# Two-layer graph neural network with gathered edges, segment maximum and normalised MLPs

A Trainium2 kernel in raw Bass, and a series of changes to it. Each change is traced through the code, then its result is given.

Nodes are processed in units of 512 rows and edges in groups of 512, each cut into four tiles of 128. The SP queue loads and stores node rows and spills tables to DRAM, while the Pool queue gathers edge rows by index in three streams and at the end scatters finished rows into `out`. TensorE does transposes and products into PSUM, ScalarE does ReLUs, copies, sums of squares and roots, and VectorE does statistics, reciprocals, scaling and index arithmetic. Counting semaphores order the engines; buffers rotate over two or four slots, and the DMAs repeated per unit or group have a completion semaphore per slot. On the Pool queue, `issued_pair` waits on `s_issued` after every second indirect DMA.

## The inputs

The reference program's inputs, by name, type and shape:

~~~text
x: float32 [100000, 128]
src: int32 [25000]
dst: int32 [25000]
L0_gnn_W1: float32 [256, 128]
L0_gnn_b1: float32 [128]
L0_gnn_W2: float32 [128, 128]
L0_gnn_b2: float32 [128]
L1_gnn_W1: float32 [128, 128]
L1_gnn_b1: float32 [128]
L1_gnn_W2: float32 [128, 128]
L1_gnn_b2: float32 [128]
L1_gnn_Wres: float32 [128, 128]
L1_gnn_bres: float32 [128]
~~~

## The kernel

This version passes the check below. Parts that the changes do not touch are left out, as marked.

~~~python
from contextlib import ExitStack
import concourse.bass as bass
from concourse import mybir
FP32 = mybir.dt.float32
BF16 = mybir.dt.bfloat16
FP16 = mybir.dt.float16
I32 = mybir.dt.int32
ALU = mybir.AluOpType
ACT = mybir.ActivationFunctionType
AX = mybir.AxisListType
P = 128
EPS = 1e-5
TILES = 4
ROWS = TILES * P
SLOTS = 4
BIG = 1 << 21
LOWEST = -3.0e38
PART = 512
def gnn_program(nc, x, src, dst, e_w1, e_b1, e_w2, e_b2, w1, b1, w2, b2, wres, bres, out):
    N, D = x.shape
    E = src.shape[0]
    UNITS = -(-N // ROWS)
    BODIES = UNITS // SLOTS
    assert UNITS == BODIES * SLOTS and N % 32 == 0
    GROUPS = -(-E // ROWS)
    OF_PARITY = [len(range(q, GROUPS, 2)) for q in range(2)]
    ETILES = GROUPS * TILES
    FULL = E // P
    REST = E - FULL * P
    STEPS = GROUPS + 3
    HEAD = 8
    FIRST_A = HEAD + STEPS
    BORDER = FIRST_A + GROUPS // 2
    FIRST_B = BORDER + SLOTS
    FIRST_C = FIRST_B + STEPS
    SRC_FIRST = GROUPS - 7
    LAST = BODIES - 1
    assert FIRST_C + SLOTS < UNITS and D == P and N <= PART * PART
    ctx = ExitStack()
    with ctx:
        def sb(name, shape, dt=FP32):
            return ctx.enter_context(nc.sbuf_tensor(name, shape, dt))
        def ps(name):
            return ctx.enter_context(nc.psum_tensor(name, [P, ROWS], FP32))
        def sem(name):
            return ctx.enter_context(nc.semaphore(name))
        def sems(name, n):
            return [sem(f"{name}{i}") for i in range(n)]
        x1e_table = nc.dram_tensor("x1e_table", [2 * GROUPS * ROWS, D], FP32, kind="Internal").ap()
        x1eT_spill = nc.dram_tensor("x1eT_spill", [P, GROUPS * ROWS], FP32, kind="Internal").ap()
        src_dram = nc.dram_tensor("src_dram", [ETILES, P], FP32, kind="Internal").ap()
        mask_dram = nc.dram_tensor("mask_dram", [2, ETILES, P], BF16, kind="Internal").ap()
        ident = sb("ident", [P, P])
        center = sb("center", [P, P])
        raw = sb("raw", [P, 6, P])
        W1A, W1B, EW2, W1R, W2R, RES = range(6)
        wd = sb("wd", [P, P])
        wc1 = sb("wc1", [P, P])
        wc2 = sb("wc2", [P, P])
        wcr = sb("wcr", [P, P])
        wtmp = sb("wtmp", [P, 3, P])
        bias_cols = sb("bias_cols", [P, 3])
        brow = sb("brow", [P, 3, P])
        bsum = sb("bsum", [P, 2])
        eps_col = sb("eps_col", [P, 1])
        shared = sb("shared", [P, 6, ROWS])
        index_rows = shared[:, :, :].rearrange("p n d -> p (n d)")[:, 0:20 * P]
        index_rows = index_rows.rearrange("p (a n h e) -> p a n h e", a=2, n=5, h=2)
        idx_in = index_rows[:, 0].bitcast(I32)
        idx_f = index_rows[:, 1]
        same = sb("same", [P, 2, P])
        mask_rows = sb("mask_rows", [P, 2, 2, P], BF16)
        idx = sb("idx", [P, 4, 2 * P], I32)
        WHOLE = E // ROWS
        assert WHOLE % SLOTS == 0
        last_dst = sb("last_dst", [1, WHOLE], I32)
        stores_16 = sb("stores_16", [1, WHOLE], I32)
        x_in = sb("x_in", [P, SLOTS, ROWS])
        x1 = sb("x1", [P, 2, ROWS])
        xT = sb("xT", [P, SLOTS, ROWS])
        hT = sb("hT", [P, 2, ROWS])
        o_rows = sb("o_rows", [P, SLOTS, ROWS])
        bn_a = sb("bn_a", [P, 2, TILES, 6])
        mv = sb("mv", [P, SLOTS, 3 * TILES, 2])
        sd = sb("sd", [P, SLOTS, 3 * TILES])
        rs = sb("rs", [P, SLOTS, 3 * TILES])
        junk = sb("junk", [P, 2, ROWS])
        edge_rows = sb("edge_rows", [P, ETILES * P])
        xd_rows = sb("xd_rows", [P, SLOTS, ROWS])
        xsT = sb("xsT", [P, 2, ROWS])
        xdT = sb("xdT", [P, 2, ROWS])
        ehT = sb("ehT", [P, 2, ROWS])
        x1eT = sb("x1eT", [P, 2, ROWS])
        scanT, zT, x1e_rows = shared[:, 0:2, :], shared[:, 2:4, :], shared[:, 4:6, :]
        mask = sb("mask", [P, 2, ROWS], BF16)
        bn_z = sb("bn_z", [P, TILES, 6])
        bn_x = sb("bn_x", [P, 2, TILES, 6])
        mv_e = sb("mv_e", [P, 2, 2 * TILES, 2])
        sd_e = sb("sd_e", [P, 2, 2 * TILES])
        rs_e = sb("rs_e", [P, 2, 2 * TILES])
        zsT_sum = scanT
        sumT = xsT
        eh2T = ehT
        src_bc = sb("src_bc", [P, SLOTS, ROWS])
        steps = shared[:, 2:6, :].bitcast(FP16).rearrange("p n (h d) -> p n h d", h=2)
        match = sb("match", [P, 2, ROWS], FP16)
        deltas = sb("deltas", [P, 2, 2, P], FP16)
        first = sb("first", [P, 2])
        place_w = sb("place_w", [P, 4], FP16)
        row_number = sb("row_number", [P, 1], I32)
        src_value, valid = ehT[:, 0, 0:2 * P], ehT[:, 0, 2 * P:4 * P]
        int_parts = ehT[:, 1, :].bitcast(I32).rearrange("p (a n) -> p a n", a=2)
        parts = x1eT[:, 0, :].rearrange("p (a n) -> p a n", a=2)
        parts_above = x1eT[:, 1, :].rearrange("p (a n) -> p a n", a=2)
        places = shared[:, 0, 0:2 * ETILES].rearrange("p (n c) -> p n c", c=2)
        own_row, to_match = shared[:, 1, 0:ETILES], shared[:, 1, ETILES:2 * ETILES]
        psT = ps("psT")
        psH = ps("psH")
        psY = [ps("psY0"), ps("psY1")]
        psE = [ps(f"psE{i}") for i in range(4)]
        s_w = sem("weights_loaded")
        s_i = sem("indices_loaded")
        s_is = sem("src_indices_loaded")
        s_iz = sem("index_pads_written")
        s_last = sem("last_dst_loaded")
        s_c = sem("constants_built")
        s_turn = sem("scatter_turn")
        s_c2 = sem("center_built")
        s_dv = sem("setup_vector_steps")
        s_pe = sem("setup_tensor_steps")
        s_mst = sem("masks_stored")
        s_srcst = sem("src_values_stored")
        s_above = sem("parts_above_loaded")
        s_deltas = sem("deltas_built")
        s_place = sem("places_ready")
        s_rown = sem("row_numbers_written")
        s_issued = sem("descriptors_written")
        s_own = sem("own_rows_written")
        src_loaded = sems("src_loaded", SLOTS)
        steps_done = sem("steps_done")
        cand_done = sem("cand_done")
        match_done = sem("match_done")
        pos_done = sem("pos_done")
        places_done = sem("places_done")
        x_loaded = sems("x_loaded", SLOTS)
        stored = sems("stored", SLOTS)
        bn1_done = sem("bn1_done")
        var1_done = sem("var1_done")
        x1_done = sem("x1_done")
        t_done = sem("t_done")
        xT_done = sem("xT_done")
        w1_done = sem("w1_done")
        hT_done = sem("hT_done")
        y_done = sem("y_done")
        var2_done = sem("var2_done")
        std_done = sem("std_done")
        rstd_done = sem("rstd_done")
        o_done = sem("o_done")
        src_gathered = sems("src_gathered", SLOTS)
        dst_gathered = sems("dst_gathered", SLOTS)
        mask_loaded = sems("mask_loaded", 2)
        tx_done = sem("tx_done")
        xsT_done = sem("xsT_done")
        xdT_done = sem("xdT_done")
        eh_done = sem("eh_done")
        ehT_done = sem("ehT_done")
# ... lines 167 to 190 left out
        ye_done = sem("ye_done")
        vary_done = sem("vary_done")
        res_done = sem("res_done")
        final = sems("final", SLOTS)
        SRC_IDX_STEP = 2
        WEIGHT_STEPS = SRC_IDX_STEP + 7
        SRC_STEP = WEIGHT_STEPS + 2
        SCAT_STEP = WEIGHT_STEPS + 4
        MASK_STEP = WEIGHT_STEPS + 6
        IDX_STEP = WEIGHT_STEPS + 7
        PARTS_STEP = IDX_STEP + 4
        SETUP_STEPS = PARTS_STEP + 1
        BODY_SHIFT = (SLOTS * ROWS).bit_length() - 1
        assert SLOTS * ROWS == 1 << BODY_SHIFT
        HALF = P * P
        A_ROWS, B_ROWS, Y_ROWS = slice(0, TILES), slice(TILES, 2 * TILES), slice(2 * TILES, 3 * TILES)
        def is_unit(n):
            return 0 <= n < UNITS
        def is_group(g):
            return 0 <= g < GROUPS
        def wait(eng, s, n):
            if n > 0:
                eng.wait_ge(s, n)
        def tiles(ap):
            return ap.rearrange("p (t d) -> p t d", t=TILES)
        def cut(t):
            return slice(t * P, (t + 1) * P)
        def group_rows(g):
            return edge_rows[:, g * ROWS:(g + 1) * ROWS]
        def joint(s):
            return slice(0 if s >= 2 else TILES, 2 * TILES if s <= GROUPS else TILES)
        def is_joint(s):
            return 1 <= s <= GROUPS + 1
        def roots_of(n, y=False):
            first = 0 if is_unit(n + 2) else TILES
            last = 3 * TILES if y else 2 * TILES if is_unit(n - 3) else TILES
            return slice(first, last)
        def walk(head, dense, lead_s, step_s, lead_a, step_a, lead_b, step_b, lead_b_early=False):
            for n in range(HEAD):
                head(n)
# ... lines 231 to 248 left out
        def _(sp):
            def rows_of(a, n):
                base = min(n * ROWS, N - ROWS)
                return a[base:base + ROWS, :].rearrange("(p r) d -> p (r d)", p=P)
            def load(n):
                if is_unit(n):
                    wait(sp, x1_done, n - SLOTS + 1)
                    sp.dma_start(x_in[:, n % SLOTS, :], rows_of(x, n)).then_inc(x_loaded[n % SLOTS], 16)
            def store(n):
                if is_unit(n):
                    wait(sp, o_done, n + 1)
                    if n == UNITS - 1:
                        sp.wait_ge(stored[(n - 1) % SLOTS], 16 * ((n - 1) // SLOTS + 1))
                    sp.dma_start(rows_of(out, n), o_rows[:, n % SLOTS, :]).then_inc(stored[n % SLOTS], 16)
            def dense(n):
                load(n + SLOTS)
                store(n - 4)
                if n == UNITS + 2:
                    store(n - 3)
            def store_sources():
                sp.wait_ge(s_dv, SRC_STEP)
                for h in range(2):
                    rows = P if h == 0 else ETILES - P
                    sp.dma_start(src_dram[h * P:h * P + rows, :], src_value[0:rows, cut(h)]).then_inc(s_srcst, 16)
            def store_masks():
                sp.wait_ge(s_dv, MASK_STEP)
                for m in range(2):
                    for h in range(2):
                        rows = P if h == 0 else ETILES - P
                        sp.dma_start(mask_dram[m, h * P:h * P + rows, :], mask_rows[0:rows, m, h, :]).then_inc(s_mst, 16)
            def load_parts_above():
                sp.wait_ge(s_dv, PARTS_STEP)
                sp.dma_start(parts_above[1:P, :, :], parts[0:P - 1, :, :]).then_inc(s_above, 16)
                sp.dma_start(parts_above[0:1, :, P:2 * P], parts[P - 1:P, :, 0:P]).then_inc(s_above, 16)
# ... lines 283 to 290 left out
            def feed_s(g):
                if is_group(g):
                    wait(sp, match_done, g - 3)
                    sp.dma_start(src_bc[:, g % SLOTS, :], src_dram.rearrange("t e -> (t e)")[g * ROWS:(g + 1) * ROWS]
                                 .unsqueeze(0).broadcast_to([P, ROWS])).then_inc(src_loaded[g % SLOTS], 16)
            def lead_s():
                sp.wait_ge(s_srcst, 32)
                feed_s(0)
                feed_s(1)
            def step_s(s, n):
                dense(n)
                feed_s(s + 2)
            def load_mask(g):
                if is_group(g):
                    wait(sp, max_done, g - 1)
                    sp.dma_start(mask[:, g % 2, :], mask_dram[0].rearrange("t e -> (t e)")[g * ROWS:(g + 1) * ROWS]
                                 .unsqueeze(0).broadcast_to([P, ROWS])).then_inc(mask_loaded[g % 2], 16)
            def store_x1e(g):
                if is_group(g):
                    wait(sp, x1e_done, g + 1)
                    sp.dma_start(x1e_table[g * ROWS:(g + 1) * ROWS, :].rearrange("(t p) d -> p t d", p=P),
                                 tiles(x1e_rows[:, g % 2, :])).then_inc(tabled[g % 2], 16)
            def store_own(g):
                if is_group(g):
                    at = (GROUPS + g) * ROWS
                    wait(sp, scaled_done, g + 1)
                    sp.dma_start(x1e_table[at:at + ROWS, :].rearrange("(t p) d -> p t d", p=P),
                                 tiles(group_rows(g))).then_inc(own_tabled[g % 2], 16)
            def spill(g):
                if is_group(g):
                    wait(sp, x1eT_done, g + 1)
                    sp.dma_start(x1eT_spill[:, g * ROWS:(g + 1) * ROWS], x1eT[:, g % 2, :]).then_inc(spilled[g % 2], 16)
            def lead_a():
                sp.wait_ge(match_done, GROUPS)
                sp.wait_ge(s_mst, 64)
                load_mask(0)
# ... lines 327 to 340 left out
            def lead_b():
                for q in range(2):
                    sp.wait_ge(spilled[q], 16 * OF_PARITY[q])
                sp.wait_ge(max_done, GROUPS)
                feed_b(0)
            def step_b(s, n):
                dense(n)
                feed_b(s + 1)
            def load_indices(n, a, done):
                sp.dma_start(idx_in[:, n, 0, :], a[0:HALF].rearrange("(j p) -> j p", p=P)).then_inc(done, 16)
                sp.dma_start(idx_in[0:FULL - P, n, 1, :],
                             a[HALF:FULL * P].rearrange("(j p) -> j p", p=P)).then_inc(done, 16)
                sp.dma_start(idx_in[FULL - P:FULL - P + 1, n, 1, 0:REST],
                             a[FULL * P:E].rearrange("(j p) -> j p", j=1)).then_inc(done, 16)
            sp.wait_ge(s_iz, 1)
            load_indices(0, src, s_is)
# ... lines 357 to 369 left out
            sp.dma_start(idx_in[1:P, 4, 0, :], dst[P - 1:HALF - 1].rearrange("(j p) -> j p", p=P)).then_inc(s_i, 16)
            sp.dma_start(idx_in[0:FULL - P, 4, 1, :],
                         dst[HALF - 1:FULL * P - 1].rearrange("(j p) -> j p", p=P)).then_inc(s_i, 16)
            sp.dma_start(idx_in[FULL - P:FULL - P + 1, 4, 1, 0:REST],
                         dst[FULL * P - 1:E - 1].rearrange("(j p) -> j p", j=1)).then_inc(s_i, 16)
            sp.dma_start(last_dst[0:1, :], dst[0:WHOLE * ROWS].rearrange("(o g e) -> o g e", o=1, e=ROWS)[:, :, ROWS - 1],
                         allow_slow_non_contiguous=True).then_inc(s_last, 16)
            walk(head, dense, lead_s, step_s, lead_a, step_a, lead_b, step_b, lead_b_early=True)
            for k in range(SLOTS):
                sp.wait_ge(stored[k], 16 * BODIES)
        @block.gpsimd
        def _(pool):
            nc.gpsimd.memset(idx_in[:, 0, :, :], 0).then_inc(s_iz, 1)
            nc.gpsimd.memset(ident[:, :], 0.0)
            nc.gpsimd.memset(center[:, :], -1.0 / P).then_inc(s_c2, 1)
            nc.gpsimd.memset(idx_in[:, 1, :, :], 0)
            nc.gpsimd.memset(idx_in[:, 2, :, :], BIG)
            nc.gpsimd.memset(idx_in[:, 3:5, :, :], -1).then_inc(s_iz, 1)
            pool.wait_ge(s_c2, 1)
            nc.gpsimd.affine_select(out=ident[:, :], in_=ident[:, :], compare_op=ALU.not_equal, fill=1.0,
                                    base=0, pattern=[[-1, P]], channel_multiplier=1)
            nc.gpsimd.affine_select(out=center[:, :], in_=center[:, :], compare_op=ALU.not_equal, fill=1.0 - 1.0 / P,
                                    base=0, pattern=[[-1, P]], channel_multiplier=1).then_inc(s_c, 1)
            nc.gpsimd.iota(row_number[:, :], pattern=[[0, 1]], base=0, channel_multiplier=1).then_inc(s_rown, 1)
            nc.gpsimd.iota(idx[:, 3, 0:ETILES], pattern=[[P, ETILES]], base=GROUPS * ROWS,
                           channel_multiplier=1).then_inc(s_own, 1)
            pool.wait_ge(s_dv, SRC_IDX_STEP)
            SRC, DST, SCAT, PLACE = range(4)
            issued = [0]
            def pace(kw):
                issued[0] += 1
                if issued[0] % 2 == 0:
                    kw["engine_sem"] = s_issued
            def issued_pair():
                if issued[0] % 2 == 0:
                    pool.wait_ge(s_issued, issued[0] // 2)
            def gather(to, table, what, t, done):
                kw = {}
                pace(kw)
                nc.gpsimd.indirect_dma_start(to, None, table, bass.IndirectOffsetOnAxis(idx[:, what, t:t + 1], 0),
                                             **kw).then_inc(done, 16)
                issued_pair()
            def scatter(table, frm, t, done):
                kw = {}
                pace(kw)
                nc.gpsimd.indirect_dma_start(table, bass.IndirectOffsetOnAxis(idx[:, SCAT, t:t + 1], 0), frm, None,
                                             bounds_check=N - 1, oob_is_err=False, **kw).then_inc(done, 16)
                issued_pair()
            def gather_src(g):
                j, r = divmod(g, SLOTS)
                wait(pool, src_gathered[r], 16 * TILES * j)
                for t in range(TILES):
                    gather(edge_rows[:, cut(g * TILES + t)], x, SRC, g * TILES + t, src_gathered[r])
            def gather_dst(g):
                j, r = divmod(g, SLOTS)
                wait(pool, dst_gathered[r], 16 * TILES * j)
                wait(pool, tx_done, g - SLOTS + 1)
                for t in range(TILES):
                    gather(xd_rows[:, r, cut(t)], x, DST, g * TILES + t, dst_gathered[r])
            for g in range(SRC_FIRST):
                gather_src(g)
                if g == GROUPS // 2:
                    pool.wait_ge(s_dv, IDX_STEP)
                    for d in range(SLOTS):
                        gather_dst(d)
            late = SRC_FIRST
            for g in range(SLOTS, GROUPS):
                gather_dst(g)
                if g % 4 == 0 and late < GROUPS:
                    gather_src(late)
                    late += 1
            assert late == GROUPS
            for q in range(2):
                pool.wait_ge(tabled[q], 16 * OF_PARITY[q])
                pool.wait_ge(own_tabled[q], 16 * OF_PARITY[q])
            pool.wait_ge(s_place, 4)
            for g in range(GROUPS):
                j, r = divmod(g, SLOTS)
                wait(pool, z_gathered[r], 16 * TILES * j)
                for t in range(TILES):
                    gather(edge_rows[:, cut(g * TILES + t)], x1e_table, PLACE, g * TILES + t, z_gathered[r])
            def stores_needed(g):
                top = g + SLOTS - 1
                earlier = pool.value_load(stores_16[0:1, top:top + 1], min_val=0, max_val=16 * LAST)
                return pool.snap(earlier + 16)
            pool.wait_ge(s_dv, SETUP_STEPS)
            count = stores_needed(0)
            for g in range(GROUPS):
                j, r = divmod(g, SLOTS)
                wait(pool, final[r], 16 * TILES * j)
                pool.wait_ge(res_done, g + 1)
                if g < WHOLE and r == 0:
                    for k in range(SLOTS):
                        pool.wait_ge(stored[k], count)
                    pool.nop().then_inc(s_turn, 1)
                elif g == WHOLE:
                    for k in range(SLOTS):
                        pool.wait_ge(stored[k], 16 * BODIES)
                for t in range(TILES):
                    if t == TILES - 1 and r == SLOTS - 1 and g + 1 < WHOLE:
                        count = stores_needed(g + 1)
                    scatter(out, edge_rows[:, cut(g * TILES + t)], g * TILES + t, final[r])
            for r in range(SLOTS):
                pool.wait_ge(final[r], 16 * TILES * len(range(r, GROUPS, SLOTS)))
        @block.vector
        def _(dve):
            v = nc.vector
            step = [0]
            def link(ins):
                step[0] += 1
                ins.then_inc(s_dv, 1)
                dve.wait_ge(s_dv, step[0])
            def stats(bn, rows, done):
                for t in range(TILES):
                    last = v.bn_stats(bn[:, t, :], rows[:, cut(t)])
                last.then_inc(done, 1)
            def center_scale(to, rows, mv, rs, done):
                for t in range(TILES):
                    last = v.tensor_scalar(to[:, cut(t)], rows[:, cut(t)], mv[:, t, 0:1], rs[:, t:t + 1],
                                           ALU.subtract, ALU.mult)
                last.then_inc(done, 1)
            def norm1_stats(n):
                if is_unit(n):
                    dve.wait_ge(x_loaded[n % SLOTS], 16 * (n // SLOTS + 1))
                    stats(bn_a[:, n % 2, :, :], x_in[:, n % SLOTS, :], bn1_done)
            def norm1_var(n):
                if is_unit(n):
                    dve.wait_ge(bn1_done, n + 1)
                    for t in range(TILES):
                        last = v.bn_aggr(mv[:, (n - 2) % SLOTS, t, :], bn_a[:, n % 2, t, :])
                    last.then_inc(var1_done, 1)
            def recip(n, y=False):
                part = roots_of(n, y)
                dve.wait_ge(std_done, n + 3)
                v.reciprocal(rs[:, n % SLOTS, part], sd[:, n % SLOTS, part]).then_inc(rstd_done, 1)
            def norm1_scale(n):
                if is_unit(n):
                    slot = (n - 2) % SLOTS
                    dve.wait_ge(rstd_done, n + 1)
                    wait(dve, t_done, n - 1)
                    center_scale(x1[:, n % 2, :], x_in[:, n % SLOTS, :], mv[:, slot, A_ROWS, :], rs[:, slot, A_ROWS],
                                 x1_done)
            def finish(n):
                if is_unit(n):
# ... lines 514 to 517 left out
                    wait(dve, stored[n % SLOTS], 16 * (n // SLOTS))
                    v.tensor_tensor(tiles(o_rows[:, n % SLOTS, :]), tiles(psY[n % 2][:, :]),
                                    rs[:, slot, B_ROWS].unsqueeze(2).broadcast_to([P, TILES, P]),
                                    ALU.mult).then_inc(o_done, 1)
            def dense(n):
# ... lines 523 to 543 left out
            def keep_places(g):
                if is_group(g):
                    dve.wait_ge(pos_done, g + 1)
                    v.tensor_copy(places[:, g * TILES:(g + 1) * TILES, :],
                                  psE[2 + g % 2][:, 0:2 * TILES]
                                  .rearrange("p (n c) -> p n c", c=2)).then_inc(places_done, 1)
            def lead_s():
                dve.wait_ge(s_above, 32)
                v.tensor_tensor(deltas[:, :, :, :].rearrange("p a h j -> p a (h j)"), parts, parts_above,
                                ALU.subtract).then_inc(s_deltas, 1)
# ... lines 554 to 561 left out
            def lead_a():
                dve.wait_ge(places_done, GROUPS)
                dve.wait_ge(s_own, 1)
                v.tensor_copy(own_row, idx[:, 3, 0:ETILES]).then_inc(s_place, 1)
                dve.wait_ge(s_place, 1)
                v.scalar_tensor_tensor(out=to_match, in0=places[:, :, 0], scalar=-float(P), in1=own_row, op0=ALU.add,
# ... lines 568 to 570 left out
                dve.wait_ge(s_place, 3)
                v.tensor_tensor(idx[:, 3, 0:ETILES], to_match, own_row, ALU.add).then_inc(s_place, 1)
            def z_stats(g):
                if is_group(g):
                    dve.wait_ge(bt_done, g + 1)
                    stats(bn_z, psE[3], bnz_done)
            def xs_stats(g, which):
                if is_group(g):
                    if which[0] == 0:
                        dve.wait_ge(src_gathered[g % SLOTS], 16 * TILES * (g // SLOTS + 1))
                    for t in which:
                        last = v.bn_stats(bn_x[:, g % 2, t, :], edge_rows[:, cut(g * TILES + t)])
                    if which[-1] == TILES - 1:
                        last.then_inc(bnx_done, 1)
# ... lines 585 to 598 left out
            def both_recip(s):
                if is_joint(s):
                    part = joint(s)
                    dve.wait_ge(stde_done, s)
                    v.reciprocal(rs_e[:, s % 2, part], sd_e[:, s % 2, part]).then_inc(rstde_done, 1)
# ... lines 604 to 660 left out
            def lead_b():
                dve.wait_ge(eh_done, GROUPS)
# ... lines 663 to 713 left out
            def set_scatters():
                link(v.tensor_tensor(same[:, :, :], idx_f[:, 1, :, :], idx_f[:, 3, :, :], ALU.is_equal))
                link(v.scalar_tensor_tensor(out=idx_f[:, 2, :, :], in0=same[:, :, :], scalar=float(BIG),
                                            in1=idx_f[:, 2, :, :], op0=ALU.mult, op1=ALU.add))
                assert step[0] == SCAT_STEP
            def set_masks():
                link(v.tensor_tensor(same[:, :, :], idx_f[:, 1, :, :], idx_f[:, 4, :, :], ALU.is_equal))
                v.tensor_scalar(mask_rows[:, 0, :, :], same[:, :, :], 1.0, -LOWEST, ALU.subtract, ALU.mult)
                link(v.tensor_copy(mask_rows[:, 1, :, :], same[:, :, :]))
                assert step[0] == MASK_STEP
            def set_indices():
                dve.wait_ge(s_pe, 4)
                v.tensor_copy(idx[:, 1, :], psE[1][:, 0:2 * P])
                link(v.tensor_copy(idx[:, 2, :], psE[1][:, 2 * P:4 * P]))
                assert step[0] == IDX_STEP
# ... lines 729 to 739 left out
            def set_stores():
                dve.wait_ge(s_last, 16)
                link(v.tensor_scalar(stores_16[:, :], last_dst[:, :], BODY_SHIFT, 4, ALU.arith_shift_right,
                                     ALU.logical_shift_left))
                assert step[0] == SETUP_STEPS
# ... lines 745 to 747 left out
                    set_sources()
                    set_scatters()
                if n == 2:
                    set_masks()
                if n == 3:
                    set_indices()
                    set_parts()
                if n == 4:
                    set_stores()
            walk(head, dense, lead_s, step_s, lead_a, step_a, lead_b, step_b)
        @block.scalar
        def _(act):
            a = nc.scalar
            for n, w in enumerate((e_w1[0:P, :], e_w1[P:2 * P, :], e_w2, w1, w2, wres)):
                act.dma_start(raw[:, n, :], w).then_inc(s_w, 16)
            for n, c in enumerate((e_b1, e_b2, b1)):
                act.dma_start(bias_cols[:, n:n + 1], c.rearrange("(p o) -> p o", o=1)).then_inc(s_w, 16)
            for n, r in enumerate((b2, bres)):
                act.dma_start(brow[:, n, :], r.unsqueeze(0).broadcast_to([P, P])).then_inc(s_w, 16)
            def relu(n):
                if is_unit(n):
                    act.wait_ge(w1_done, n + 1)
                    wait(act, y_done, n - 1)
                    a.activation(hT[:, n % 2, :], psH[:, :], ACT.Relu, bias=bias_cols[:, 2:3]).then_inc(hT_done, 1)
            def copy_xT(n):
                if is_unit(n):
                    act.wait_ge(t_done, n + 1)
                    wait(act, y_done, n - 3)
                    a.activation(xT[:, n % SLOTS, :], psT[:, :], ACT.Copy, bias=1.0).then_inc(xT_done, 1)
            def squares(unused, rows, var, done):
                for t in range(TILES):
                    last = a.activation(unused[:, cut(t)], rows[:, cut(t)], ACT.Square, scale=P ** -0.5,
                                        accum_out=var[:, t, 1:2])
                last.then_inc(done, 1)
            def norm2_var(n):
                if is_unit(n):
                    act.wait_ge(y_done, n + 1)
                    squares(junk[:, 0, :], psY[n % 2], mv[:, (n + 3) % SLOTS, B_ROWS, :], var2_done)
            def root(n, y=False):
                part = roots_of(n, y)
                if is_unit(n + 2):
                    act.wait_ge(var1_done, n + 3)
                if is_unit(n - 3):
                    act.wait_ge(var2_done, n - 2)
                a.activation(sd[:, n % SLOTS, part], mv[:, n % SLOTS, part, 1], ACT.Sqrt,
                             bias=eps_col[:, 0:1]).then_inc(std_done, 1)
            def finish(n):
                if is_unit(n):
                    slot = (n + 3) % SLOTS
                    act.wait_ge(rstd_done, n + 6)
                    wait(act, stored[n % SLOTS], 16 * (n // SLOTS))
                    for t in range(TILES):
                        last = a.activation(o_rows[:, n % SLOTS, cut(t)], psY[n % 2][:, cut(t)], ACT.Copy,
                                            scale=rs[:, slot, TILES + t:TILES + t + 1])
                    last.then_inc(o_done, 1)
            def dense(n):
                norm2_var(n - 3)
                relu(n - 1)
                root(n)
                copy_xT(n)
                if n < FIRST_B:
                    finish(n - 3)
            def head(n):
                if n == 0:
                    copy_xT(0)
                    root(0)
                else:
                    dense(n)
            def nothing():
                pass
            def step_s(s, n):
                dense(n)
# ... lines 820 to 827 left out
            def relu0(g):
                if is_group(g):
                    act.wait_ge(eh_done, g + 1)
                    wait(act, m_done, g - 1)
                    a.activation(ehT[:, g % 2, :], psE[0][:, :], ACT.Relu, bias=bias_cols[:, 0:1]).then_inc(ehT_done, 1)
            def both_roots(s):
                if is_joint(s):
                    part = joint(s)
                    act.wait_ge(vare_done, s)
                    a.activation(sd_e[:, s % 2, part], mv_e[:, s % 2, part, 1], ACT.Sqrt,
                                 bias=eps_col[:, 0:1]).then_inc(stde_done, 1)
            def scale_xs(s):
                g = s - 1
                if is_group(g):
                    act.wait_ge(rstde_done, s)
                    act.wait_ge(tx_done, g + 1)
                    for t in range(TILES):
                        rows = edge_rows[:, cut(g * TILES + t)]
                        last = a.activation(rows, rows, ACT.Copy,
                                            scale=rs_e[:, s % 2, TILES + t:TILES + t + 1])
                    last.then_inc(scaled_done, 1)
            def copy_x1eT(g):
                if is_group(g):
                    q = g % 2
                    act.wait_ge(xt_done, g + 1)
                    wait(act, spilled[q], 16 * (g // 2))
                    a.activation(x1eT[:, q, :], psE[1][:, :], ACT.Copy, bias=1.0).then_inc(x1eT_done, 1)
            def step_a(s, n, h):
                copy_x1eT(s - 3)
                both_roots(s)
                copy_xsd(s)
                scale_xs(s)
                if n is not None and h == 0:
                    relu(n - 1)
                    copy_xT(n)
                if n is not None and h == 1:
                    root(n)
                relu0(s)
                if n is not None and h == 0:
                    norm2_var(n - 3)
                if n is not None and h == 1:
                    finish(n - 3)
            def relu1(g):
                if is_group(g):
                    act.wait_ge(we_done, g + 1)
                    wait(act, ye_done, g - 1)
                    a.activation(eh2T[:, g % 2, :], psE[1][:, :], ACT.Relu, bias=bias_cols[:, 2:3]).then_inc(eh2_done, 1)
            def y_var(g, n):
                if is_group(g):
                    act.wait_ge(ye_done, g + 1)
                    squares(junk[:, 1, :], psE[2 + g % 2], mv[:, n % SLOTS, Y_ROWS, :], vary_done)
            def y_ready(g):
                if is_group(g):
                    act.wait_ge(vary_done, g + 1)
            def finish1(g, n):
                if is_group(g):
                    act.wait_ge(rstd_done, n + 3)
                    for t in range(TILES):
                        at = 2 * TILES + t
                        last = a.activation(edge_rows[:, cut(g * TILES + t)], psE[2 + g % 2][:, cut(t)],
                                            ACT.Copy, scale=rs[:, n % SLOTS, at:at + 1])
                    last.then_inc(res_done, 1)
            def step_b(s, n):
                finish1(s - 3, n - 1)
                norm2_var(n - 3)
                relu(n - 1)
                relu1(s - 1)
                y_var(s - 2, n)
                copy_xT(n)
                y_ready(s - 2)
                root(n, is_group(s - 2))
            root(-2)
            root(-1)
            act.wait_ge(s_w, 16 * 11)
            walk(head, dense, nothing, step_s, nothing, step_a, nothing, step_b)
        @block.tensor
        def _(pe):
            t_ = nc.tensor
            def transpose4(to, rows, done=None):
                for t in range(TILES):
                    last = t_.transpose(to[:, cut(t)], rows[:, cut(t)], ident[:, :])
                if done is not None:
                    last.then_inc(done, 1)
            def product_rows(to, h, xt, done):
                for t in range(TILES):
                    t_.matmul(to[:, cut(t)], h[:, cut(t)], wc2[:, :], start=t == 0, stop=False, skip_group_check=True)
                    last = t_.matmul(to[:, cut(t)], xt[:, cut(t)], wcr[:, :], start=False, stop=t == TILES - 1,
                                     skip_group_check=True)
                last.then_inc(done, 1)
            def first_product(n):
                if is_unit(n):
                    pe.wait_ge(xT_done, n + 1)
                    wait(pe, hT_done, n)
                    t_.matmul(psH[:, :], wc1[:, :], xT[:, n % SLOTS, :], start=True, stop=True).then_inc(w1_done, 1)
            def transposed(n):
                if is_unit(n):
                    pe.wait_ge(x1_done, n + 1)
                    wait(pe, xT_done, n)
                    transpose4(psT, x1[:, n % 2, :], t_done)
            def second_product(n):
                if is_unit(n):
                    pe.wait_ge(hT_done, n + 1)
                    wait(pe, o_done, n - 1)
                    product_rows(psY[n % 2], hT[:, n % 2, :], xT[:, n % SLOTS, :], y_done)
            def first_half(n):
                first_product(n - 1)
                transposed(n)
            def dense(n):
                first_half(n)
                second_product(n - 2)
            def transpose_indices():
                pe.wait_ge(s_dv, SCAT_STEP)
                for n in range(2):
                    for h in range(2):
                        last = t_.transpose(psE[1][:, cut(2 * n + h)], idx_f[:, 1 + n, h, :], ident[:, :])
                last.then_inc(s_pe, 1)
            def head(n):
                if n > 0:
                    dense(n)
                if n == 2:
                    transpose_indices()
            def lead_s():
                pe.wait_ge(s_dv, IDX_STEP)
                pe.wait_ge(s_deltas, 1)
# ... lines 952 to 961 left out
            def place(g):
                if is_group(g):
# ... lines 964 to 966 left out
                    for t in range(TILES):
                        to = psE[2 + q][:, 2 * t:2 * t + 2]
                        t_.matmul(to, match[:, q, cut(t)], place_w[:, 0:2], start=True, stop=False,
                                  skip_group_check=True)
                        t_.matmul(to, steps[:, r, 0, cut(t)], place_w[:, 2:4], start=False, stop=False,
                                  skip_group_check=True)
                        last = t_.matmul(to, steps[:, r, 1, cut(t)], place_w[:, 2:4], start=False, stop=True,
                                         skip_group_check=True)
                    last.then_inc(pos_done, 1)
            def step_s(s, n):
                candidates(s - 1)
                first_half(n)
                second_product(n - 2)
                place(s - 2)
            def lead_a():
                pe.wait_ge(match_done, GROUPS)
                pe.wait_ge(places_done, GROUPS)
# ... lines 984 to 992 left out
            def edge_product1(g):
                if is_group(g):
                    q = g % 2
                    pe.wait_ge(xsT_done, g + 1)
                    pe.wait_ge(xdT_done, g + 1)
                    t_.matmul(psE[0][:, :], wd[:, :], xdT[:, q, :], start=True, stop=False)
                    t_.matmul(psE[0][:, :], raw[:, W1B, :], xsT[:, q, :], start=False, stop=True).then_inc(eh_done, 1)
            def edge_product2(g):
                if is_group(g):
                    pe.wait_ge(ehT_done, g + 1)
                    wait(pe, max_done, g)
                    t_.matmul(psE[2][:, :], raw[:, EW2, :], ehT[:, g % 2, :], start=True, stop=True).then_inc(m_done, 1)
            def transpose_z(g):
                if is_group(g):
                    pe.wait_ge(zT_done, g + 1)
                    wait(pe, x1e_done, g)
                    transpose4(psE[3], zT[:, g % 2, :], bt_done)
# ... lines 1010 to 1026 left out
            def transpose_src(g):
                if is_group(g):
                    pe.wait_ge(z_gathered[g % SLOTS], 16 * TILES * (g // SLOTS + 1))
                    wait(pe, sum_done, g)
                    transpose4(psE[0], group_rows(g), zt_done)
# ... lines 1032 to 1043 left out
            def lead_b():
                pe.wait_ge(x1eT_done, GROUPS)
                pe.wait_ge(max_done, GROUPS)
            def step_b(s, n):
                first_half(n)
                edge_product3(s - 1)
                transpose_src(s)
                second_product(n - 2)
                edge_product4(s - 1)
            pe.wait_ge(s_c, 1)
            pe.wait_ge(s_dv, 1)
            for h in range(2):
                last = t_.transpose(psE[0][:, cut(h)], idx_f[:, 0, h, :], ident[:, :])
            last.then_inc(s_pe, 1)
            transposed(0)
# ... lines 1059 to 1068 left out
_INS = ["x", "src", "dst", "L0_gnn_W1", "L0_gnn_b1", "L0_gnn_W2", "L0_gnn_b2", "L1_gnn_W1", "L1_gnn_b1",
        "L1_gnn_W2", "L1_gnn_b2", "L1_gnn_Wres", "L1_gnn_bres"]
def kernel(**inputs):
    import numpy as np
    import concourse.bacc as bacc
    from concourse.bass_utils import run_bass_kernel_spmd
    nc = bacc.Bacc("TRN2", target_bir_lowering=False, num_devices=1)
    arrays, args = {}, []
    for name in _INS:
        a = np.ascontiguousarray(inputs[name])
        arrays[f"in_{name}"] = a
        args.append(nc.dram_tensor(f"in_{name}", a.shape, mybir.dt.from_np(a.dtype), kind="ExternalInput").ap())
    shape = inputs["x"].shape
    args.append(nc.dram_tensor("out_0", shape, FP32, kind="ExternalOutput").ap())
    gnn_program(nc, *args)
    r = run_bass_kernel_spmd(nc, [arrays], core_ids=[0])
    return r.results[0]["out_0"]
~~~

## The check

Each version is built for the chip and then run in the instruction-level simulator with its race detector on. The run must end, and the outputs must be finite and agree with the reference within bounds. A version can fail by a data race (a PSUM bank conflict among them), a semaphore race, a deadlock, NaN or inf, wrong values, a read of memory that it has not written, or a refusal by the build. The simulator fills memory that was never written with NaN and refuses most reads of bytes that still belong to an earlier tile.

## Change 1, to the kernel above

~~~diff
--- before.py
+++ after.py
@@ -63,6 +63,7 @@
         brow = sb("brow", [P, 3, P])
         bsum = sb("bsum", [P, 2])
         eps_col = sb("eps_col", [P, 1])
+        spare = sb("spare", [P, 2 * ETILES])
         shared = sb("shared", [P, 6, ROWS])
         index_rows = shared[:, :, :].rearrange("p n d -> p (n d)")[:, 0:20 * P]
         index_rows = index_rows.rearrange("p (a n h e) -> p a n h e", a=2, n=5, h=2)
@@ -396,13 +397,15 @@
             pool.wait_ge(s_dv, SRC_IDX_STEP)
             SRC, DST, SCAT, PLACE = range(4)
             issued = [0]
+            limit = pool.alloc_register("last_row")
+            pool.reg_mov(limit, N - 1)
             def pace(kw):
                 issued[0] += 1
-                if issued[0] % 2 == 0:
-                    kw["engine_sem"] = s_issued
+                return kw
             def issued_pair():
                 if issued[0] % 2 == 0:
-                    pool.wait_ge(s_issued, issued[0] // 2)
+                    at = issued[0] // 2 - 1
+                    nc.gpsimd.memset(spare[:, at:at + 1], 0.0)
             def gather(to, table, what, t, done):
                 kw = {}
                 pace(kw)
@@ -413,7 +416,7 @@
                 kw = {}
                 pace(kw)
                 nc.gpsimd.indirect_dma_start(table, bass.IndirectOffsetOnAxis(idx[:, SCAT, t:t + 1], 0), frm, None,
-                                             bounds_check=N - 1, oob_is_err=False, **kw).then_inc(done, 16)
+                                             bounds_check=limit, oob_is_err=False, **kw).then_inc(done, 16)
                 issued_pair()
             def gather_src(g):
                 j, r = divmod(g, SLOTS)
~~~

The change replaces the `engine_sem` and `s_issued` wait after every second indirect DMA with a memset of the next `spare` column, and gives the scatters their bound in the register `limit`. Two things are to be checked: whether descriptor generation stays safe with no wait on `s_issued`, and whether `limit` still holds `N - 1` at every scatter.

The data waits of the four indirect streams are untouched: `src_gathered[r]`, `dst_gathered[r]`, `z_gathered[r]` and `final[r]` must each reach `16 * TILES * j` before a slot is reused. So at most 16 DMAs per stream are open, 64 in all. The Trainium skill's DMA page counts 144 descriptors of 16 bytes per side for a 128-partition transfer, which makes 9216 if these indirect DMAs take as many; a ring of 16 KiB on 16 partitions holds 16384. Descriptor generation stays within the ring. In the printed lines planes 1 and 2 of `idx` are written before the Pool queue's wait for `IDX_STEP` and plane 3 before its wait for `s_place`, both of which stay, so the indices are settled when descriptors are generated.

The memsets add no conflict. Four streams of `ETILES` DMAs make `2 * ETILES` calls that reach the memset, and `at` runs from 0 to `2 * ETILES - 1`, each a column of its own in a buffer that the diff introduces.

`pool.reg_mov(limit, N - 1)` runs once on the Pool queue, ahead of the first gather. The Pool block is printed whole, and no later line of it writes `limit`; `stores_needed` takes its values from `value_load` and `snap`. Every scatter compares with `N - 1`, and since `N <= PART * PART` = 262144, entries raised by `BIG` = 2097152 still drop out.

Verdict: it passes the check.

Result: the version passed the check.

## Change 2, to the kernel above

~~~diff
--- before.py
+++ after.py
@@ -84,7 +84,7 @@
         mv = sb("mv", [P, SLOTS, 3 * TILES, 2])
         sd = sb("sd", [P, SLOTS, 3 * TILES])
         rs = sb("rs", [P, SLOTS, 3 * TILES])
-        junk = sb("junk", [P, 2, ROWS])
+        junk = sb("junk", [P, ROWS])
         edge_rows = sb("edge_rows", [P, ETILES * P])
         xd_rows = sb("xd_rows", [P, SLOTS, ROWS])
         xsT = sb("xsT", [P, 2, ROWS])
@@ -774,15 +774,15 @@
                     act.wait_ge(t_done, n + 1)
                     wait(act, y_done, n - 3)
                     a.activation(xT[:, n % SLOTS, :], psT[:, :], ACT.Copy, bias=1.0).then_inc(xT_done, 1)
-            def squares(unused, rows, var, done):
+            def squares(rows, var, done):
                 for t in range(TILES):
-                    last = a.activation(unused[:, cut(t)], rows[:, cut(t)], ACT.Square, scale=P ** -0.5,
+                    last = a.activation(junk[:, cut(t)], rows[:, cut(t)], ACT.Square, scale=P ** -0.5,
                                         accum_out=var[:, t, 1:2])
                 last.then_inc(done, 1)
             def norm2_var(n):
                 if is_unit(n):
                     act.wait_ge(y_done, n + 1)
-                    squares(junk[:, 0, :], psY[n % 2], mv[:, (n + 3) % SLOTS, B_ROWS, :], var2_done)
+                    squares(psY[n % 2], mv[:, (n + 3) % SLOTS, B_ROWS, :], var2_done)
             def root(n, y=False):
                 part = roots_of(n, y)
                 if is_unit(n + 2):
@@ -875,7 +875,7 @@
             def y_var(g, n):
                 if is_group(g):
                     act.wait_ge(ye_done, g + 1)
-                    squares(junk[:, 1, :], psE[2 + g % 2], mv[:, n % SLOTS, Y_ROWS, :], vary_done)
+                    squares(psE[2 + g % 2], mv[:, n % SLOTS, Y_ROWS, :], vary_done)
             def y_ready(g):
                 if is_group(g):
                     act.wait_ge(vary_done, g + 1)
~~~

The change shrinks `junk` to a single `[P, ROWS]` buffer, into which both `norm2_var` and `y_var` now write their squares. Two things are to be checked: whether no instruction reads the contents of `junk`, and whether in `step_b` the writes of `norm2_var(n - 3)` to `junk` are known complete before `y_var(s - 2, n)` writes the same columns.

In `squares` the `Square` output goes to `junk[:, cut(t)]`, and the sum that matters goes through `accum_out=var[:, t, 1:2]` into `mv`, which `root` reads. The printed code uses `junk` only as this discarded output, so sharing it needs only its writes ordered.

In `step_b`, `norm2_var(n - 3)` writes all four column blocks and raises `var2_done` to `n - 2` on the last. Then come `relu(n - 1)`, `relu1(s - 1)` and `y_var(s - 2, n)`; the only printed wait for `var2_done`, at `n - 2`, stands in `root(n, ...)`, after all of them. `relu` waits for `w1_done` at `n`, from `first_product(n - 1)`, which needed only `xT_done` and `hT_done` of the preceding step. `y_var` waits for `ye_done` at `s - 1`, the product of group `s - 2`, which TensorE calls in its step `s - 1`.

At `s = 2`, the first group, `y_var` therefore writes columns 0 to 127 with no printed wait proving the earlier square there complete; the Trainium skill's ScalarE page says back-to-back ACTIVATEs overlap. This write-write race breaks the check's rule; the discarded values would not harm a chip's result.

Verdict: it fails with a data race.

Result: the version failed with a data race.

~~~text
RaceCondition: Single-core race (core 0)
WRITE(junk) without proper synchronization with prior op WRITE(junk) which is Activation instruction #1414, but this WRITE is only synchronized with Activation instructions through #1412.
Prior Instruction I-14059 : ACT Activation wait:S[y_done]>=88 out=[dt.float32@junk_set:[[512, 128], [1, 128]], dt.float32@mv_set+57:[[96, 128], [1, 1]]] in=[dt.float32@psY1_set:[[512, 128], [1, 128]], 0, 0.08838834764831845, 0] func=ActivationFunctionType.Square 
Current Instruction I-14069 : ACT Activation wait:S[ye_done]>=1 out=[dt.float32@junk_set:[[512, 128], [1, 128]], dt.float32@mv_set+65:[[96, 128], [1, 1]]] in=[dt.float32@psE2_set:[[512, 128], [1, 128]], 0, 0.08838834764831845, 0] func=ActivationFunctionType.Square 
~~~

## Change 3, on top of change 1

~~~diff
--- before.py
+++ after.py
@@ -63,7 +63,7 @@
         brow = sb("brow", [P, 3, P])
         bsum = sb("bsum", [P, 2])
         eps_col = sb("eps_col", [P, 1])
-        spare = sb("spare", [P, 2 * ETILES])
+        spare = sb("spare", [P, 1])
         shared = sb("shared", [P, 6, ROWS])
         index_rows = shared[:, :, :].rearrange("p n d -> p (n d)")[:, 0:20 * P]
         index_rows = index_rows.rearrange("p (a n h e) -> p a n h e", a=2, n=5, h=2)
@@ -135,7 +135,6 @@
         s_deltas = sem("deltas_built")
         s_place = sem("places_ready")
         s_rown = sem("row_numbers_written")
-        s_issued = sem("descriptors_written")
         s_own = sem("own_rows_written")
         src_loaded = sems("src_loaded", SLOTS)
         steps_done = sem("steps_done")
@@ -404,8 +403,7 @@
                 return kw
             def issued_pair():
                 if issued[0] % 2 == 0:
-                    at = issued[0] // 2 - 1
-                    nc.gpsimd.memset(spare[:, at:at + 1], 0.0)
+                    nc.gpsimd.memset(spare[:, :], 0.0)
             def gather(to, table, what, t, done):
                 kw = {}
                 pace(kw)
~~~

The change shrinks `spare` to one column, has every memset in `issued_pair` write that column, and removes the semaphore `s_issued`. Two things are to be checked: whether each memset of `spare` is ordered after the previous memset of the same bytes, and whether no instruction still names `s_issued`.

`spare` is now `[P, 1]`, and every call of `issued_pair` that finds `issued[0]` even writes `spare[:, :]`. In `gather_src(0)`, `divmod(0, SLOTS)` gives `j` = 0, so `wait` emits nothing. The queue receives two gathers, a memset, two gathers, and a second memset over the same 128 partitions. Neither memset has a `then_inc`, and no wait stands between them.

The Trainium skill's GPSIMD page says that a completion gates whatever waits on the instruction's semaphore and does not hold back the next Pool instruction. The second write thus has no proven order after the first: a write-write race on `spare`, already inside group 0. A chip would take no harm, since each core serves the same 16 partitions in both memsets and both store 0.0; it is the check's rule that is broken.

In the version it starts from, `pace` counts and returns `kw`, and `issued_pair` holds a memset in place of the wait. The two Pool lines that used `s_issued` are already gone, so deleting its declaration leaves no dangling name there, and the race decides.

Verdict: it fails with a data race.

Result: the version failed with a data race.

~~~text
RaceCondition: Single-core race (core 0)
WRITE(spare) without proper synchronization with prior op WRITE(spare) which is Pool instruction #18, but this WRITE is only synchronized with Pool instructions through #14.
Prior Instruction I-1574 :  PL Memset out=[dt.float32@spare_set:[[1, 128], [1, 1]]] mode=Const constant=0 
Current Instruction I-1581 :  PL Memset out=[dt.float32@spare_set:[[1, 128], [1, 1]]] mode=Const constant=0 
~~~

## Change 4, on top of change 1

~~~diff
--- before.py
+++ after.py
@@ -135,7 +135,6 @@
         s_deltas = sem("deltas_built")
         s_place = sem("places_ready")
         s_rown = sem("row_numbers_written")
-        s_issued = sem("descriptors_written")
         s_own = sem("own_rows_written")
         src_loaded = sems("src_loaded", SLOTS)
         steps_done = sem("steps_done")
@@ -404,8 +403,7 @@
                 return kw
             def issued_pair():
                 if issued[0] % 2 == 0:
-                    at = issued[0] // 2 - 1
-                    nc.gpsimd.memset(spare[:, at:at + 1], 0.0)
+                    nc.gpsimd.memset(spare[:, :], 0.0)
             def gather(to, table, what, t, done):
                 kw = {}
                 pace(kw)
~~~

The change makes every memset in `issued_pair` clear the whole of `spare` instead of one column, and removes the semaphore `s_issued`. Two things are to be checked: whether the removed `s_issued` has no remaining use, and whether successive memsets over all of `spare` are ordered against each other.

In the version it starts from, `pace` increments `issued[0]` and returns `kw` without an `engine_sem`, and `issued_pair` holds a memset where the wait on `s_issued` stood. The Pool block is printed whole and names the semaphore nowhere else, so deleting the declaration strands no line of it.

The memset's target is now `spare[:, :]`, all `2 * ETILES` columns, where each call used to take column `at` alone. Consecutive calls overlap in every byte. For group 0, `wait(pool, src_gathered[r], 16 * TILES * j)` has a count of 0 and emits no instruction, so the order is gather, gather, memset, gather, gather, memset. The first memset raises no semaphore, and the Pool queue waits on nothing between it and the second.

Order on that queue is no proof of completion: consecutive Pool instructions are no barrier between the cores, and a completion gates whatever waits on the instruction's semaphore but does not hold back the next Pool instruction. The second memset races with the first as write over write. Both store 0.0 from the same cores to the same partitions, so a chip would be unharmed; the check's race rule is what is broken.

Verdict: it fails with a data race.

Result: the version failed with a data race.

~~~text
RaceCondition: Single-core race (core 0)
WRITE(spare) without proper synchronization with prior op WRITE(spare) which is Pool instruction #18, but this WRITE is only synchronized with Pool instructions through #14.
Prior Instruction I-1574 :  PL Memset out=[dt.float32@spare_set:[[392, 128], [1, 392]]] mode=Const constant=0 
Current Instruction I-1581 :  PL Memset out=[dt.float32@spare_set:[[392, 128], [1, 392]]] mode=Const constant=0 
~~~
